# A change to a kernel

A Trainium2 kernel in raw Bass. Each change is traced through the code before it is run; then its result is given, and at the end why.

## The inputs

From the reference program:

~~~python
kernel_name = 'mk_prb_d1_jaxref_r8_6be1d0'
_drawn_inputs = setup_inputs
def setup_inputs(seed: int=0):
    np.random.seed(seed)
    _w = jnp.asarray
    def _L0_attn_setup():
        import jax, jax.numpy as jnp
        import numpy as np
        import math
        HIDDEN = 128
        HEADS = 16
        HEAD_DIM = HIDDEN // HEADS
        B, S = (2, 256)
        def _xavier(key, shape):
            fan_in, fan_out = (shape[1], shape[0])
            limit = math.sqrt(6.0 / (fan_in + fan_out))
            return jax.random.uniform(key, shape, jnp.float32, -limit, limit)
        key = jax.random.key(seed)
        ks = jax.random.split(key, 5)
        x = jax.random.normal(ks[0], (B, S, HIDDEN), jnp.float32)
        Wq = _xavier(ks[1], (HIDDEN, HIDDEN))
        Wk = _xavier(ks[2], (HIDDEN, HIDDEN))
        Wv = _xavier(ks[3], (HIDDEN, HIDDEN))
        Wo = _xavier(ks[4], (HIDDEN, HIDDEN))
        bq = jnp.zeros((HIDDEN,), jnp.float32)
        bk = jnp.zeros((HIDDEN,), jnp.float32)
        bv = jnp.zeros((HIDDEN,), jnp.float32)
        bo = jnp.zeros((HIDDEN,), jnp.float32)
        return {'x': x, 'Wq': Wq, 'bq': bq, 'Wk': Wk, 'bk': bk, 'Wv': Wv, 'bv': bv, 'Wo': Wo, 'bo': bo}
    _L0_attn_in = _L0_attn_setup()
    def _L0_ffn_setup():
        import jax, jax.numpy as jnp
        import numpy as np
        key = jax.random.key(seed)
        k1, k2, k3 = jax.random.split(key, 3)
        B, T, D, E = (4, 256, 128, 8)
        x = jax.random.normal(k1, (B, T, D), dtype=jnp.float32)
        gate_w = jax.random.normal(k2, (E, D), dtype=jnp.float32) * (1.0 / np.sqrt(D))
        bound = float(np.sqrt(6.0 / (D + D)))
        We = jax.random.uniform(k3, (E, D, D), dtype=jnp.float32, minval=-bound, maxval=bound)
        return {'x': x, 'gate_w': gate_w, 'We': We}
    _L0_ffn_in = _L0_ffn_setup()
    _d = {'L0_attn_x': _L0_attn_in['x'], 'L0_attn_Wq': _L0_attn_in['Wq'], 'L0_attn_bq': _L0_attn_in['bq'], 'L0_attn_Wk': _L0_attn_in['Wk'], 'L0_attn_bk': _L0_attn_in['bk'], 'L0_attn_Wv': _L0_attn_in['Wv'], 'L0_attn_bv': _L0_attn_in['bv'], 'L0_attn_Wo': _L0_attn_in['Wo'], 'L0_attn_bo': _L0_attn_in['bo'], 'L0_ffn_gate_w': _L0_ffn_in['gate_w'], 'L0_ffn_We': _L0_ffn_in['We']}
    _x0 = _d['L0_attn_x']
    _d['L0_attn_x'] = jax.random.normal(jax.random.fold_in(jax.random.key(seed), 1), (32, 256, 128), dtype=_x0.dtype)
    del _x0
    return _d
def setup_inputs(seed=0):
    import zlib
    import numpy as np
    out = dict(_drawn_inputs(seed))
    spreads = {'L0_attn_bq': (0.0, 0.582),
     'L0_attn_bk': (0.0, 0.8),
     'L0_attn_bv': (0.0, 0.1),
     'L0_attn_bo': (0.0, 0.1)}
    factors = {}
    for name, (base, spread) in spreads.items():
        noise = np.random.default_rng([zlib.crc32(name.encode()), seed]).standard_normal(out[name].shape)
        drawn = base * np.exp(spread * noise) if base else spread * noise
        out[name] = jnp.asarray(drawn.astype(out[name].dtype))
    for name, factor in factors.items():
        out[name] = (out[name] * factor).astype(out[name].dtype)
    return out
~~~

## The kernel

This version passes the check below. Parts that the changes do not touch are left out, as marked.

~~~python
from contextlib import ExitStack
import concourse.bass as bass
from concourse import mybir
FP32 = mybir.dt.float32
BF16 = mybir.dt.bfloat16
FP32R = mybir.dt.float32r
U32 = mybir.dt.uint32
ALU = mybir.AluOpType
ACT = mybir.ActivationFunctionType
AX = mybir.AxisListType
NSEQ, S, D = 32, 256, 128
H, HD = 16, 8
E = 8
P = 128
QT = S // P
NB = 4
PRE, NXT = 2, 3
PARTS = 3
PART_ROWS = PARTS * HD
MAX_PARTS = 2
MAX_ROW = PARTS * PART_ROWS
ZERO_ROWS = HD
MASK_ROW = MAX_ROW + ZERO_ROWS
STEPS = 3
MASK_ROWS = -(-P // STEPS)
ALL_ROWS = MASK_ROW + MASK_ROWS
HALF = P // 2
HG = 4
NG = H // HG
ITEMS = 3 * NG
LAG = 4
VW = 32
VGRP = 2
OW = HD + 1
VG = D + E
EH = 4
SCALE = float(HD) ** -0.5
EPS = 1e-5
TINY, MASKED, FIRST_STEP = -23, 27, 64
A_STEPS = [2.0 ** (FIRST_STEP - i * (MASKED - TINY)) for i in range(STEPS)]
B_STEPS = [-(2.0 ** (MASKED - FIRST_STEP + i * (MASKED - TINY))) for i in range(STEPS)]
HIGH_BITS = 0xFFFFF000
GAP, TOTAL, GATES, SHARE, WEIGHT = range(1, 6)
SUM_Q0, SUM_Q1, PAIRS, FOURS, RESULT = range(1, 6)
def head(grp, c):
    return (grp // VGRP) * VGRP * HG + c * VGRP + grp % VGRP
def stand_alone(eng, passed):
    eng.sem_inc(passed, 1)
class Seq:
    def __init__(self, i, c):
        self.i, self.c = i, c
    def __add__(self, k):
        return Seq(self.i, self.c + k)
    @property
    def n(self):
        return self.i * NB + self.c
    @property
    def buf(self):
        return self.c % NB
    @property
    def turn(self):
        return self.i + self.c // NB
    @property
    def none(self):
        return isinstance(self.i, int) and self.n < 0
def upto(seq, per=1, k=None, unit=1):
    return 0 if seq.none else (seq.n * per + (per if k is None else k)) * unit
def bass_block(nc, x, wq, wk, bq, bk, wv, bv, wo, bo, gate, we, out):
    ctx = ExitStack()
    with ctx:
        def sb(name, shape, dt=FP32):
            return ctx.enter_context(nc.sbuf_tensor(name, shape, dt))
        def sbs(name, shape, dt=FP32, n=NB):
            return [sb(f"{name}{b}", shape, dt) for b in range(n)]
        def pb(name):
            return ctx.enter_context(nc.psum_tensor(name, [P, 512], FP32))
        def sem(name):
            return ctx.enter_context(nc.semaphore(name))
        def sems(*names):
            return [sem(n) for n in names]
# ... lines 81 to 83 left out
        we_hl = sb("we_hl", [P, 2, E, D], FP32R)
        wvg_sb = sb("wvg_sb", [P, VG])
        wo_sb = sb("wo_sb", [P, D])
        we_sb = sb("we_sb", [P, E, D])
        bv_sb = sb("bv_sb", [P, 1])
        bv_wide = sb("bv_wide", [P, P])
        bias_out = sb("bias_out", [P, D])
        ident = sb("ident", [P, P])
        q_steps = sb("q_steps", [P, P], BF16)
        k_steps = sb("k_steps", [P, P], BF16)
# ... lines 94 to 101 left out
        qstack = sbs("qstack", [P, H, S], BF16)
        kstack = sbs("kstack", [P, H, S], BF16)
# ... lines 104 to 113 left out
        w_high = sb("w_high", [P, E, D])
        parts = sb("parts", [P, 2, PARTS, S], BF16)
        rest = sb("rest", [P, 2, S])
# ... lines 117 to 139 left out
        scoreT_ps = [pb(f"scoreT_ps{b}") for b in range(2)]
        oT_ps = pb("oT_ps")
        m0, m1, m2 = pb("m0"), pb("m1"), pb("m2")
        moe_ps = [m1, m2]
        scratch = [nc.dram_tensor(f"scratch{b}", [3 * PARTS, P, S], BF16, kind="Internal").ap() for b in range(NB)]
        ld_qk, ld_bqk, ld_w, ld_we, ld_bias, pool_const, dve_const, pe_bias, dve_bias = sems(
            "ld_qk", "ld_bqk", "ld_w", "ld_we", "ld_bias", "pool_const", "dve_const", "pe_bias", "dve_bias")
        dve_stack, pool_fill, pool_zero, dve_zero, dve_weights, act_weights = sems(
            "dve_stack", "pool_fill", "pool_zero", "dve_zero", "dve_weights", "act_weights")
        dma_fill = {b: sem(f"dma_fill{b}") for b in range(PRE, NB)}
        dma_first = sem("dma_first")
        pool_steps, ld_zero = sems("pool_steps", "ld_zero")
        dma_x = sems(*(f"dma_x{b}" for b in range(NB)))
        dma_scratch_q, dma_scratch_k = sems("dma_scratch_q", "dma_scratch_k")
        dma_stack = sems(*(f"dma_stack{b}" for b in range(NB)))
        dma_max, dma_out = sems("dma_max", "dma_out")
        dve_stats, dve_mv, pool_eps, pool_rstd, xn_done = sems("dve_stats", "dve_mv", "pool_eps", "pool_rstd", "xn_done")
        pe_xnT, act_xnT, dve_halves, act_high, pool_xb = sems("pe_xnT", "act_xnT", "dve_halves", "act_high", "pool_xb")
        pe_qk, act_part1, dve_rest, act_part2, pool_part3 = sems("pe_qk", "act_part1", "dve_rest", "act_part2", "pool_part3")
        pe_score, dve_max, pe_mT, act_mT, dve_mT = sems("pe_score", "dve_max", "pe_mT", "act_mT", "dve_mT")
        pe_vg, act_v, dve_top, dve_index, dve_hit, act_gate, dve_total, pool_gate = sems(
            "pe_vg", "act_v", "dve_top", "dve_index", "dve_hit", "act_gate", "dve_total", "pool_gate")
        pe_scoreT, act_exp, pe_pv, act_oT = sems("pe_scoreT", "act_exp", "pe_pv", "act_oT")
        pe_moe, dve_lower, act_upper, pool_sum = sems("pe_moe", "dve_lower", "act_upper", "pool_sum")
        pe_o, dve_den, dve_o, pe_oTn, act_oTn, pe_y, dve_out = sems(
            "pe_o", "dve_den", "dve_o", "pe_oTn", "act_oTn", "pe_y", "dve_out")
        dve_passed, pe_passed, sp_passed, pool_passed = sems("dve_passed", "pe_passed", "sp_passed", "pool_passed")
        NSTACK = 6
        NQK, NW, CONSTS = 2, 4, 8
        x_t = x.rearrange("(s q p) d -> s p q d", q=QT, p=P)
        out_t = out.rearrange("(s q p) d -> s p q d", q=QT, p=P)
        def over_slots(slot):
            for s in range(NSEQ + 2):
                slot(Seq(0, s), s)
        def has(s, k):
            return 0 <= s + k < NSEQ
        def behind(t, s, n):
            k = -1 if n >= LAG else -2
            return (t + k, (n - LAG) % ITEMS) if has(s, k) else (None, None)
        block = ctx.enter_context(nc.Block())
        @block.sync
        def _(sp):
            sp.dma_start(x_sb[0][:], x_t[0]).then_inc(dma_x[0], 16)
            sp.dma_start(wqk_sb[:, 0, :], wq).then_inc(ld_qk, 16)
            sp.dma_start(wqk_sb[:, 1, :], wk).then_inc(ld_qk, 16)
            sp.dma_start(x_sb[1][:], x_t[1]).then_inc(dma_x[1], 16)
            sp.dma_start(bqk_sb[:, 0:1], bq.unsqueeze(1)).then_inc(ld_bqk, 16)
            sp.dma_start(bqk_sb[:, 1:2], bk.unsqueeze(1)).then_inc(ld_bqk, 16)
            sp.wait_ge(pool_const, 1)
            for b in range(NB):
# ... lines 190 to 194 left out
            sp.dma_start(wvg_sb[:, D:VG], gate).then_inc(ld_w, 16)
            sp.dma_start(bias_out[:], bo.unsqueeze(0).to_broadcast([P, D])).then_inc(ld_bias, 16)
            sp.dma_start(we_sb[:], we.rearrange("e d m -> d e m")).then_inc(ld_we, 16)
            sp.dma_start(x_sb[3][:], x_t[3]).then_inc(dma_x[3], 16)
            def store(fin):
                sp.wait_ge(dve_out, upto(fin))
                sp.dma_start(out_t[fin.n], out_sb[:]).then_inc(dma_out, 16)
            def stacks(pre, s):
                last = pre + (-NB)
                scr = scratch[pre.buf]
                sp.wait_ge(act_part1, upto(pre))
                sp.wait_ge(act_part2, upto(pre, per=2))
                sp.dma_start(scr[2 * PARTS + 1:].rearrange("a r t -> r a t"), parts[:, 1, 0:PARTS - 1]).then_inc(dma_scratch_k, 16)
                sp.wait_ge(pool_part3, upto(pre, per=2, k=1))
                sp.dma_start(scr[0:PARTS].rearrange("a r t -> r a t"), parts[:, 0]).then_inc(dma_scratch_q, 16)
                sp.wait_ge(pool_part3, upto(pre, per=2))
                sp.dma_start(scr[PARTS + 1:2 * PARTS + 1].rearrange("a r t -> r a t"), parts[:, 1]).then_inc(dma_scratch_k, 16)
                sp.wait_ge(pe_scoreT, upto(last, per=ITEMS))
                sp.wait_ge(pe_score, upto(last, per=ITEMS))
                stand_alone(sp, sp_passed)
                if s < 0:
                    sp.wait_ge(dve_stack, 2 * (s + PRE + 1))
                    sp.wait_ge(ld_zero, 16 * NB)
                rows = scr.rearrange("a (d h) t -> (a d) h t", h=H)
                qs, ks = qstack[pre.buf], kstack[pre.buf]
                def load(heads, sem):
                    sp.wait_ge(dma_scratch_q, upto(pre, unit=16))
                    for r in range(PARTS):
                        n = PART_ROWS + (ZERO_ROWS if r == PARTS - 1 else 0)
                        sp.dma_start(qs[r * PART_ROWS:r * PART_ROWS + n, heads], rows[0:n, heads]).then_inc(sem, 16)
                    sp.wait_ge(dma_scratch_k, upto(pre, per=2, unit=16))
                    for r in range(PARTS):
                        turned = PART_ROWS + ZERO_ROWS + r * HD
                        sp.dma_start(ks[r * PART_ROWS:(r + 1) * PART_ROWS, heads],
                                     rows[turned:turned + PART_ROWS, heads]).then_inc(sem, 16)
                if s == -PRE:
                    load(slice(0, H // 2), dma_first)
                    load(slice(H // 2, H), dma_stack[pre.buf])
                else:
                    load(slice(0, H), dma_stack[pre.buf])
            def slot(t, s):
                if has(s, -3):
                    store(t + (-3))
                if has(s, -1):
                    m = t + (-1)
                    sp.wait_ge(dve_mT, upto(m))
                    for part in range(MAX_PARTS):
                        sp.dma_start(qstack[m.buf][MAX_ROW + part:MAX_ROW + part + 1], mT[:, part]).then_inc(dma_max, 16)
                if has(s, NB):
                    new = t + NB
                    sp.wait_ge(xn_done, upto(t))
                    sp.wait_ge(pool_xb, upto(t))
                    sp.dma_start(x_sb[new.buf][:], x_t[new.n]).then_inc(dma_x[new.buf], 16)
                if has(s, PRE):
                    stacks(t + PRE, s)
            for s in range(-PRE, 0):
                stacks(Seq(0, s + PRE), s)
            for b in range(PRE, NB):
                sp.dma_start(qstack[b][MASK_ROW:ALL_ROWS], qstack[0][MASK_ROW:ALL_ROWS]).then_inc(dma_fill[b], 16)
                sp.dma_start(kstack[b][MAX_ROW:ALL_ROWS], kstack[0][MAX_ROW:ALL_ROWS]).then_inc(dma_fill[b], 16)
            over_slots(slot)
            store(Seq(0, NSEQ - 1))
            sp.wait_ge(dma_out, upto(Seq(0, NSEQ - 1), unit=16))
        @block.gpsimd
        def _(pool):
            g = nc.gpsimd
            def spread(nxt):
                pool.wait_ge(dve_mv, upto(nxt))
                stand_alone(pool, pool_passed)
                g.tensor_scalar(var_eps[:], mv[:, :, 1], 1.0, EPS, ALU.mult, ALU.add).then_inc(pool_eps, 1)
                pool.wait_ge(pool_eps, upto(nxt))
                pool.wait_ge(xn_done, upto(nxt + (-1)))
                stand_alone(pool, pool_passed)
                g.tensor_tensor(rstd[:], var_eps[:], minus_half[:], ALU.pow).then_inc(pool_rstd, 1)
# ... lines 269 to 273 left out
                for q in range(QT):
                    ins = g.tensor_scalar(xn[:, q, :], x_sb[nxt.buf][:, q, :], mv[:, q, 0:1], rstd[:, q:q + 1],
                                          ALU.subtract, ALU.mult)
                ins.then_inc(xn_done, 1)
            def part3(pre):
                for c in range(2):
                    pool.wait_ge(act_part2, upto(pre, per=2, k=c + 1))
                    pool.wait_ge(dma_scratch_q, upto(pre + (-1), unit=16))
                    pool.wait_ge(dma_scratch_k, upto(pre + (-1), per=2, unit=16))
                    g.tensor_tensor(parts[:, c, 2, :], rest[:, c, :], parts[:, c, 1, :], ALU.subtract).then_inc(pool_part3, 1)
            def mask_step(i):
                g.affine_select(out=k_steps[:], in_=k_steps[:], compare_op=ALU.is_gt, fill=B_STEPS[i],
                                base=1 + i - STEPS * MASK_ROW, pattern=[[-1, P]], channel_multiplier=STEPS).then_inc(pool_steps, 1)
                pool.wait_ge(pool_steps, 2 * i + 1)
                g.affine_select(out=q_steps[:], in_=q_steps[:], compare_op=ALU.not_equal, fill=A_STEPS[i],
                                base=STEPS * MASK_ROW - i, pattern=[[1, P]], channel_multiplier=-STEPS).then_inc(pool_steps, 1)
                pool.wait_ge(pool_steps, 2 * i + 2)
            def fill_vaug(b):
                g.memset(vaug[b][:], 0.0).then_inc(pool_zero, 1)
                pool.wait_ge(pool_zero, 1 + b)
                vv = vaug[b][:].rearrange("p q h c -> p (q h c)")
                ins = g.memset(bass.AP(tensor=vv.tensor, offset=vv.offset + HD,
                                       ap=[list(vv.ap[0]), [VGRP * VW, QT * H // VGRP], [VW + OW, VGRP]]), 1.0)
                ins.then_inc(pool_fill, 1)
            def sum_tile(m, q):
                pool.wait_ge(dve_lower, upto(m, per=2, k=q + 1))
                pool.wait_ge(act_upper, upto(m, per=2, k=q + 1))
                g.tensor_tensor(fours[:, :, q, :], lower[:, :, q, :], upper[:, :, q, :], ALU.add).then_inc(pool_sum, 1)
            def gates(t, k):
                if k == GAP:
# ... lines 304 to 317 left out
                if k == WEIGHT:
                    pool.wait_ge(pool_gate, upto(t, per=WEIGHT, k=SHARE))
                    pool.wait_ge(dve_lower, upto(t + (-NB), per=2))
                    pool.wait_ge(act_upper, upto(t + (-NB), per=2))
                    ins = g.tensor_tensor(weight[t.buf][:], share[:, :, 0], share[:, :, 1], ALU.add)
                ins.then_inc(pool_gate, 1)
            def slot(t, s):
                fin = t + (-2)
                for n in range(ITEMS):
                    if n == 0 and has(s, 0):
                        pool.wait_ge(dma_x[t.buf], 16 * (t.turn + 1))
                        if s == 0:
                            pool.wait_ge(dve_bias, 1)
                        g.tensor_tensor(xb[t.buf][:], x_sb[t.buf][:],
                                        bias_out[:].unsqueeze(1).to_broadcast([P, QT, D]), ALU.add).then_inc(pool_xb, 1)
                    if n == 0 and has(s, -2):
                        sum_tile(fin, 1)
                    if n == 1 and has(s, -2):
                        pool.wait_ge(pool_sum, upto(fin, per=RESULT, k=SUM_Q1))
                        g.tensor_tensor(pairs[:], fours[:, 0:2], fours[:, 2:4], ALU.add).then_inc(pool_sum, 1)
                    if n == 2 and has(s, 0):
                        gates(t, GAP)
                    if n == 3 and has(s, -2):
                        pool.wait_ge(pool_sum, upto(fin, per=RESULT, k=PAIRS))
                        g.tensor_tensor(mixed[:], pairs[:, 0], pairs[:, 1], ALU.add).then_inc(pool_sum, 1)
                    if n == 4 and has(s, PRE):
                        part3(t + PRE)
                    if n == 5 and has(s, -2):
                        pool.wait_ge(pool_sum, upto(fin, per=RESULT, k=FOURS))
                        pool.wait_ge(pool_xb, upto(fin))
                        pool.wait_ge(dve_out, upto(fin + (-1)))
                        g.tensor_tensor(res[:], mixed[:], xb[fin.buf][:], ALU.add).then_inc(pool_sum, 1)
                    if n == 5 and has(s, 0):
                        gates(t, TOTAL)
                    if n == 5 and has(s, NXT):
                        normalise(t + NXT)
                    if n == 7 and has(s, 0):
                        gates(t, GATES)
                        gates(t, SHARE)
                        gates(t, WEIGHT)
                    if n == 7 and has(s, -1):
                        sum_tile(t + (-1), 0)
# ... lines 360 to 366 left out
            g.iota(expert_no[:], pattern=[[1, E]], base=0, channel_multiplier=0).then_inc(pool_const, 1)
            g.memset(q_steps[:], 0.0).then_inc(pool_const, 1)
            g.memset(k_steps[:], 0.0).then_inc(pool_const, 1)
            pool.wait_ge(pool_const, CONSTS)
            mask_step(0)
            mask_step(1)
            spread(Seq(0, 0))
            mask_step(2)
            g.affine_select(out=k_steps[:], in_=k_steps[:], compare_op=ALU.is_ge, fill=1.0,
                            base=-MASK_ROW, pattern=[[0, P]], channel_multiplier=1).then_inc(pool_steps, 1)
            fill_vaug(0)
            spread(Seq(0, 1))
            fill_vaug(1)
            part3(Seq(0, 0))
            spread(Seq(0, 2))
            fill_vaug(2)
            part3(Seq(0, 1))
            fill_vaug(3)
            over_slots(slot)
        @block.scalar
        def _(act):
            a = nc.scalar
            def take_exp(f, k):
                grp, j = k // 3, k % 3
                pr = probs[grp]
                act.wait_ge(pe_scoreT, upto(f, per=ITEMS, k=k + 1))
                if j == 0:
                    act.wait_ge(pe_pv, upto(f + (-1), per=NG, k=grp + 1))
                if j < 2:
                    o = pr[:, 0:3:2, 2 * j:2 * j + 2, :].rearrange("p b h c -> p h b c")
# ... lines 397 to 401 left out
            def take_values(t, s):
                act.wait_ge(pe_vg, upto(t))
                act.wait_ge(dve_index, upto(t + (-1)))
                a.copy(logits[:], m1[:, 0:QT * VG].rearrange("p (q c) -> p q c", q=QT)[:, :, D:VG])
                act.wait_ge(pe_pv, upto(t + (-NB), per=NG))
                if s < NB:
                    act.wait_ge(pool_fill, 1 + s)
                for q in range(QT):
                    v = vaug[t.buf][:, q].rearrange("p h c -> p (h c)")
# ... lines 411 to 415 left out
            def part1(pre):
                act.wait_ge(pe_qk, upto(pre))
                act.wait_ge(dma_scratch_q, upto(pre + (-1), unit=16))
                act.wait_ge(dma_scratch_k, upto(pre + (-1), per=2, unit=16))
                for c in range(2):
                    ins = a.activation(parts[:, c, 0, :], m2[:, c * S:(c + 1) * S], ACT.Identity, bias=bqk_sb[:, c:c + 1])
                ins.then_inc(act_part1, 1)
            def part2(pre):
                for c in range(2):
                    act.wait_ge(dve_rest, upto(pre, per=2, k=c + 1))
                    a.copy(parts[:, c, 1, :], rest[:, c, :]).then_inc(act_part2, 1)
            def copy_input(nxt):
                act.wait_ge(pe_xnT, upto(nxt))
                a.copy(xnT[nxt.buf][:], m1[:, 0:S]).then_inc(act_xnT, 1)
            def round_input(nxt):
                act.wait_ge(dve_halves, upto(nxt, per=2, k=1))
                act.wait_ge(pe_moe, upto(nxt + (-NB), per=4))
                a.copy(xnT_hl[nxt.buf][:, 0], xnT_high[:]).then_inc(act_high, 1)
# ... lines 434 to 441 left out
            def slot(t, s):
                mix, fin = t + (-1), t + (-2)
                for n in range(ITEMS):
                    if n == 1 and has(s, 0):
                        take_values(t, s)
                    if n == 1 and has(s, -1):
                        act.wait_ge(pe_mT, upto(mix))
                        act.wait_ge(dma_max, upto(mix + (-1), per=MAX_PARTS, unit=16))
                        a.copy(mT[:, 0], m0[0:H, 0:S]).then_inc(act_mT, 1)
                    if n == 2 and has(s, PRE):
                        part1(t + PRE)
                    if n == 6 and has(s, -2):
                        act.wait_ge(pe_pv, upto(fin, per=NG))
                        act.wait_ge(pe_o, upto(fin + (-1)))
                        a.copy(oT[:].rearrange("p r t -> p (r t)"), oT_ps[:]).then_inc(act_oT, 1)
                    if n == 11 and has(s, NXT):
                        copy_input(t + NXT)
                    if n == 11 and has(s, -1):
                        upper_experts(mix, 1)
                    if n == 11 and has(s, NXT):
                        round_input(t + NXT)
                    f, k = behind(t, s, n)
                    if f:
                        take_exp(f, k)
                    if n == 3 and has(s, PRE):
                        part2(t + PRE)
                    if n == 3 and has(s, 0):
                        act.wait_ge(pool_gate, upto(t, per=WEIGHT, k=GAP))
                        act.wait_ge(pool_gate, upto(t + (-1), per=WEIGHT, k=GATES))
                        a.activation(numer[:, :, 1], gap[:], ACT.Exp).then_inc(act_gate, 1)
                    if n == 5 and has(s, -1):
                        upper_experts(mix, 0)
                    if n == 10 and has(s, -2):
                        act.wait_ge(pe_oTn, upto(fin))
                        act.wait_ge(pe_y, upto(fin + (-1)))
                        a.copy(oTn[:], m0[:, 0:S]).then_inc(act_oTn, 1)
            act.wait_ge(pool_const, 2)
            a.activation(table_load[:], minus_half[:], ACT.Exp)
            act.wait_ge(dve_weights, 1)
            a.copy(wqk_hl[:, 0], w_high[:, 0:2]).then_inc(act_weights, 1)
            for k in range(NXT):
                round_input(Seq(0, k))
                act.wait_ge(dve_halves, upto(Seq(0, k), per=2))
                copy_input(Seq(0, k))
                if k == 0:
                    act.wait_ge(ld_bqk, 16 * 2)
                if k < PRE:
                    part1(Seq(0, k))
                    part2(Seq(0, k))
            act.wait_ge(dve_weights, 3)
            a.copy(we_hl[:, 0], w_high[:]).then_inc(act_weights, 1)
            over_slots(slot)
        @block.vector
        def _(dve):
            v = nc.vector
            def take_max(t, n):
                dve.wait_ge(pe_score, upto(t, per=ITEMS, k=n + 1))
                grp, j = n // 3, n % 3
                if j == 0:
                    o, w = negmax[t.buf][:, 0, head(grp, 0):head(grp, HG - 1) + 1:VGRP], HG
                else:
# ... lines 503 to 506 left out
            def best_experts(t):
                dve.wait_ge(act_v, upto(t))
                dve.wait_ge(pool_gate, upto(t + (-1), per=WEIGHT, k=GAP))
                stand_alone(dve, dve_passed)
                for q in range(QT):
                    ins = v.max(top[:, q, :], logits[:, q, :])
                ins.then_inc(dve_top, 1)
            def best_numbers(t):
                dve.wait_ge(dve_top, upto(t))
                dve.wait_ge(dve_hit, upto(t + (-1)))
                stand_alone(dve, dve_passed)
                for q in range(QT):
                    ins = v.max_index(topi[:, q, :], top[:, q, :], logits[:, q, :])
                ins.then_inc(dve_index, 1)
            def hits(t):
                dve.wait_ge(dve_index, upto(t))
                dve.wait_ge(pool_gate, upto(t + (-1), per=WEIGHT, k=SHARE))
                v.tensor_tensor(hit[:], expert_no[:].unsqueeze(1).unsqueeze(1).to_broadcast([P, QT, 2, E]),
                                topi[:, :, 0:2].unsqueeze(3).to_broadcast([P, QT, 2, E]), ALU.is_equal).then_inc(dve_hit, 1)
            def total(t):
                dve.wait_ge(pool_gate, upto(t, per=WEIGHT, k=TOTAL))
                v.reciprocal(rtotal[:], egap1[:]).then_inc(dve_total, 1)
            def lower_experts(m, q):
                dve.wait_ge(pe_moe, upto(m, per=4, k=2 * q + 1))
                dve.wait_ge(pool_gate, upto(m, per=WEIGHT))
                dve.wait_ge(pool_sum, upto(m + (-1), per=RESULT, k=q + 1))
                v.tensor_tensor(lower[:, :, q, :], m1[:].rearrange("p (e m) -> p e m", e=EH),
                                weight[m.buf][:, q, 0:EH].unsqueeze(2).to_broadcast([P, EH, D]),
                                ALU.mult).then_inc(dve_lower, 1)
            def outputs(first, width):
                o = m0[:, first:QT * S]
                return bass.AP(tensor=o.tensor, offset=o.offset,
                               ap=[list(o.ap[0]), [VW, QT * H // VGRP], [OW, VGRP], [1, width]])
            def high_half(full, high):
                return v.tensor_scalar(high.bitcast(U32), full.bitcast(U32), HIGH_BITS, None, ALU.bitwise_and)
            def low_half(full, high, low):
                return v.tensor_tensor(low, full, high, ALU.subtract)
            def halve_input(nxt, s):
                if s < 0:
                    dve.wait_ge(pe_xnT, upto(nxt))
                else:
                    dve.wait_ge(act_xnT, upto(nxt))
                dve.wait_ge(act_high, upto(nxt + (-1)))
                high_half(m1[:, 0:S], xnT_high[:]).then_inc(dve_halves, 1)
                dve.wait_ge(dve_halves, upto(nxt, per=2, k=1))
                dve.wait_ge(pe_moe, upto(nxt + (-NB), per=4))
                low_half(m1[:, 0:S], xnT_high[:], xnT_hl[nxt.buf][:, 1]).then_inc(dve_halves, 1)
            def measure(nxt):
                dve.wait_ge(dma_x[nxt.buf], 16 * (nxt.turn + 1))
                dve.wait_ge(dve_mv, upto(nxt + (-1)))
                stand_alone(dve, dve_passed)
                for q in range(QT):
                    ins = v.bn_stats(stats[:, q, :], x_sb[nxt.buf][:, q, :])
                ins.then_inc(dve_stats, 1)
            def moments(nxt):
                dve.wait_ge(dve_stats, upto(nxt))
                dve.wait_ge(xn_done, upto(nxt + (-1)))
                stand_alone(dve, dve_passed)
                for q in range(QT):
                    ins = v.bn_aggr(mv[:, q, :], stats[:, q, :])
                ins.then_inc(dve_mv, 1)
            def take_rest(pre):
                dve.wait_ge(act_part1, upto(pre))
                dve.wait_ge(pool_part3, upto(pre + (-1), per=2))
                for c in range(2):
                    v.scalar_tensor_tensor(rest[:, c, :], m2[:, c * S:(c + 1) * S], bqk_sb[:, c:c + 1],
                                           parts[:, c, 0, :], ALU.add, ALU.subtract).then_inc(dve_rest, 1)
            def slot(t, s):
                mix, fin = t + (-1), t + (-2)
                for n in range(ITEMS):
                    if has(s, 0):
                        take_max(t, n)
                    if n == 1 and has(s, NXT):
                        measure(t + NXT)
                    if n == 1 and has(s, -1):
                        dve.wait_ge(act_mT, upto(mix))
                        v.tensor_tensor(mT[:, 1], m0[0:H, 0:S], mT[:, 0], ALU.subtract).then_inc(dve_mT, 1)
                    if n == 2 and has(s, NXT):
                        moments(t + NXT)
                    if n == 2 and has(s, 0):
                        best_experts(t)
                    if n == 2 and has(s, PRE):
                        take_rest(t + PRE)
                    if n == 4 and has(s, 0):
                        best_numbers(t)
                    if n == 5 and has(s, 0):
                        hits(t)
                    if n == 6 and has(s, -1):
                        lower_experts(mix, 0)
                    if n == 6 and has(s, 0):
                        total(t)
                    if n == 8 and has(s, -2):
                        dve.wait_ge(pe_o, upto(fin))
                        ins = v.reciprocal(rden[:].rearrange("p q (c j) -> p (q c) j", j=VGRP), outputs(HD, 1)[:, :, :, 0])
                        ins.then_inc(dve_den, 1)
                    if n == 9 and has(s, -2):
                        dve.wait_ge(dve_den, upto(fin))
                        dve.wait_ge(pe_oTn, upto(fin + (-1)))
                        ins = v.tensor_tensor(o_sb[:].rearrange("p q (c j d) -> p (q c) j d", j=VGRP, d=HD), outputs(0, HD),
                                              rden[:].rearrange("p q (c j) -> p (q c) j", j=VGRP).unsqueeze(3).to_broadcast(
                                                  [P, QT * H // VGRP, VGRP, HD]), ALU.mult)
                        ins.then_inc(dve_o, 1)
                    if n == 9 and has(s, -1):
                        lower_experts(mix, 1)
                    if n == 11 and has(s, NXT):
                        halve_input(t + NXT, s)
                    if n == 11 and has(s, -2):
                        dve.wait_ge(pe_y, upto(fin))
                        dve.wait_ge(pool_sum, upto(fin, per=RESULT))
                        dve.wait_ge(dma_out, upto(fin + (-1), unit=16))
                        v.tensor_tensor(out_sb[:].rearrange("p q d -> p (q d)"), m0[:, 0:S],
                                        res[:].rearrange("p q d -> p (q d)"), ALU.add).then_inc(dve_out, 1)
            def first_normalised(nxt):
                dve.wait_ge(pool_rstd, upto(nxt))
                dve.wait_ge(pe_xnT, upto(nxt + (-1)))
                stand_alone(dve, dve_passed)
                for q in range(QT):
                    ins = v.tensor_scalar(xn[:, q, :], x_sb[nxt.buf][:, q, :], mv[:, q, 0:1], rstd[:, q:q + 1],
                                          ALU.subtract, ALU.mult)
                ins.then_inc(xn_done, 1)
            def fill_stack(stack, steps):
                v.tensor_copy(stack[HALF:P].rearrange("p h (q t) -> p (h q) t", q=QT),
                              steps[HALF:P].unsqueeze(1).to_broadcast([HALF, H * QT, P])).then_inc(dve_stack, 1)
            v.memset(bv_wide[:], 0.0).then_inc(dve_zero, 1)
            measure(Seq(0, 0))
            moments(Seq(0, 0))
            dve.wait_ge(ld_qk, 16 * NQK)
            high_half(wqk_sb[:], w_high[:, 0:2]).then_inc(dve_weights, 1)
            dve.wait_ge(dve_weights, 1)
            low_half(wqk_sb[:], w_high[:, 0:2], wqk_hl[:, 1]).then_inc(dve_weights, 1)
            first_normalised(Seq(0, 0))
            measure(Seq(0, 1))
            moments(Seq(0, 1))
            halve_input(Seq(0, 0), -3)
            dve.wait_ge(pool_const, CONSTS)
            dve.wait_ge(pool_steps, 2 * STEPS + 1)
            fill_stack(qstack[0], q_steps)
            first_normalised(Seq(0, 1))
            fill_stack(kstack[0], k_steps)
            dve.wait_ge(ld_bqk, 16 * 2)
            take_rest(Seq(0, 0))
            measure(Seq(0, 2))
            moments(Seq(0, 2))
            halve_input(Seq(0, 1), -2)
            dve.wait_ge(ld_w, 16 * NW)
            dve.wait_ge(dve_zero, 1)
            v.tensor_scalar(bv_wide[:], bv_wide[:], bv_sb[:], None, ALU.add).then_inc(dve_const, 1)
            first_normalised(Seq(0, 2))
            take_rest(Seq(0, 1))
            fill_stack(qstack[1], q_steps)
            fill_stack(kstack[1], k_steps)
            halve_input(Seq(0, 2), -1)
            dve.wait_ge(pe_bias, 1)
            dve.wait_ge(ld_bias, 16)
            v.tensor_tensor(bias_out[:], bias_out[:], m0[:, 0:D], ALU.add).then_inc(dve_bias, 1)
            dve.wait_ge(ld_we, 16)
            dve.wait_ge(act_weights, 1)
            high_half(we_sb[:], w_high[:]).then_inc(dve_weights, 1)
            dve.wait_ge(dve_weights, 3)
            low_half(we_sb[:], w_high[:], we_hl[:, 1]).then_inc(dve_weights, 1)
            over_slots(slot)
        @block.tensor
        def _(pe):
            tn = nc.tensor
            def by_halves(o, high, low, other_high, other_low):
                for first, l, r in ((True, high, other_high), (False, high, other_low), (False, low, other_high)):
                    ins = tn.matmul(o, l, r, start=first, stop=l is low)
                return ins
            def score_item(t, s, n):
                grp, j = n // 3, n % 3
                if n >= 2:
                    pe.wait_ge(dve_max, upto(t, per=ITEMS, k=n - 1))
                else:
                    pe.wait_ge(dve_max, upto(t + (-1), per=ITEMS, k=ITEMS + n - 1))
                if n == 0 and s == 0:
                    pe.wait_ge(dma_first, 16 * NSTACK)
                if n == (ITEMS // 2 if s == 0 else 0):
                    pe.wait_ge(dma_stack[t.buf], 16 * NSTACK * (t.turn + 1))
                if n == 0 and PRE <= s < NB:
                    pe.wait_ge(dma_fill[t.buf], 16 * 2)
                ps = score_ps[n % 2][:]
                qs, ks = qstack[t.buf], kstack[t.buf]
                if j == 0:
                    for c in range(HG):
                        h = head(grp, c)
                        ins = tn.matmul(ps[:, c * P:(c + 1) * P], qs[0:ALL_ROWS, h, 0:P], ks[0:ALL_ROWS, h, 0:P],
                                        start=True, stop=True)
                else:
                    for c in range(2):
                        h = head(grp, 2 * (j - 1) + c)
                        for q, top in ((0, MAX_ROW), (1, ALL_ROWS)):
                            ins = tn.matmul(ps[:, c * S + q * P:c * S + (q + 1) * P], qs[0:top, h, P:S],
                                            ks[0:top, h, q * P:(q + 1) * P], start=True, stop=True)
                ins.then_inc(pe_score, 1)
            def scoreT_item(f, n):
# ... lines 702 to 706 left out
                if n == 0:
                    pe.wait_ge(dma_max, upto(f, per=MAX_PARTS, unit=16))
                ps = scoreT_ps[n % 2][:]
                qs, ks = qstack[f.buf], kstack[f.buf]
# ... lines 711 to 738 left out
            def experts(m, d):
                q, up = d // 2, d % 2
                cols = slice(q * P, (q + 1) * P)
                by_halves(moe_ps[up][:], xnT_hl[m.buf][:, 0, cols], xnT_hl[m.buf][:, 1, cols],
                          *(we_hl[:, a, EH * up:EH * (up + 1), :].rearrange("p e m -> p (e m)") for a in range(2))
                          ).then_inc(pe_moe, 1)
            def turn_input(nxt):
                pe.wait_ge(xn_done, upto(nxt))
                for q in range(QT):
                    ins = tn.transpose(m1[:, q * P:(q + 1) * P], xn[:, q, :], ident[:])
                ins.then_inc(pe_xnT, 1)
            def project(pre):
                pe.wait_ge(dve_rest, upto(pre + (-1), per=2))
                pe.wait_ge(dve_halves, upto(pre, per=2))
                pe.wait_ge(act_high, upto(pre))
                for c in range(2):
                    ins = by_halves(m2[:, c * S:(c + 1) * S], wqk_hl[:, 0, c], wqk_hl[:, 1, c],
                                    xnT_hl[pre.buf][:, 0], xnT_hl[pre.buf][:, 1])
                ins.then_inc(pe_qk, 1)
            def slot(t, s):
                pre, mix, fin = t + PRE, t + (-1), t + (-2)
                for n in range(ITEMS):
                    f, k = behind(t, s, n)
                    if has(s, 0):
                        score_item(t, s, n)
                    if n == 1 and has(s, 0):
                        if has(s, PRE):
                            pe.wait_ge(dve_halves, upto(pre, per=2))
                        else:
                            pe.wait_ge(dve_lower, upto(fin, per=2))
                        for q in range(QT):
                            ins = tn.matmul(m1[:, q * VG:(q + 1) * VG], xnT[t.buf][:, q * P:(q + 1) * P], wvg_sb[:],
                                            start=True, stop=True)
                        ins.then_inc(pe_vg, 1)
                    if n == 1 and has(s, -1):
                        pe.wait_ge(dve_max, upto(mix, per=ITEMS))
                        if s == 1:
                            pe.wait_ge(dve_bias, 1)
                        pe.wait_ge(dve_out, upto(fin + (-1)))
                        for q in range(QT):
# ... lines 779 to 790 left out
                    if n == 4 and has(s, -1):
                        if s == 1:
                            pe.wait_ge(dve_weights, 4)
                            pe.wait_ge(act_weights, 2)
                        if has(s, 0):
                            pe.wait_ge(act_v, upto(t))
# ... lines 797 to 799 left out
                        if has(s, PRE):
                            pe.wait_ge(dve_rest, upto(pre, per=2))
                        else:
                            pe.wait_ge(act_upper, upto(fin, per=2))
# ... lines 804 to 842 left out
            pe.wait_ge(pool_const, 5)
            turn_input(Seq(0, 0))
            pe.wait_ge(dve_weights, 2)
            pe.wait_ge(act_weights, 1)
            project(Seq(0, 0))
            pe.wait_ge(act_xnT, 1)
            pe.wait_ge(dve_halves, 2)
            turn_input(Seq(0, 1))
            project(Seq(0, 1))
            pe.wait_ge(ld_w, 16 * NW)
            pe.wait_ge(dve_const, 1)
            tn.matmul(m0[:, 0:D], bv_wide[:], wo_sb[:], start=True, stop=True).then_inc(pe_bias, 1)
            pe.wait_ge(act_xnT, 2)
            pe.wait_ge(dve_halves, 4)
            turn_input(Seq(0, 2))
            pe.wait_ge(act_xnT, 3)
            over_slots(slot)
def kernel(L0_attn_x, L0_attn_Wq, L0_attn_bq, L0_attn_Wk, L0_attn_bk, L0_attn_Wv, L0_attn_bv,
           L0_attn_Wo, L0_attn_bo, L0_ffn_gate_w, L0_ffn_We):
    import numpy as np
    import concourse.bacc as bacc
    from concourse.bass_utils import run_bass_kernel_spmd
    def by_feature(w):
        w = np.asarray(w)
        return np.swapaxes(w.reshape((H, HD) + w.shape[1:]), 0, 1).reshape(w.shape)
    host = {
        "x": np.asarray(L0_attn_x).reshape(NSEQ * S, D),
        "wq": by_feature(L0_attn_Wq).T, "wk": by_feature(L0_attn_Wk).T,
        "bq": by_feature(L0_attn_bq), "bk": by_feature(L0_attn_bk),
        "wv": np.asarray(L0_attn_Wv).T, "bv": np.asarray(L0_attn_bv),
        "wo": np.asarray(L0_attn_Wo).T, "bo": np.asarray(L0_attn_bo),
        "gate": np.asarray(L0_ffn_gate_w).T, "we": np.asarray(L0_ffn_We),
    }
    nc = bacc.Bacc("TRN2", target_bir_lowering=False, num_devices=1)
    arrays, args = {}, {}
    for name, a in host.items():
        arrays[f"in_{name}"] = np.ascontiguousarray(a)
        args[name] = nc.dram_tensor(f"in_{name}", a.shape, FP32, kind="ExternalInput").ap()
    out = nc.dram_tensor("out", (NSEQ * S, D), FP32, kind="ExternalOutput").ap()
    bass_block(nc, out=out, **args)
    r = run_bass_kernel_spmd(nc, [arrays], core_ids=[0])
    return r.results[0]["out"].reshape(NSEQ, S, D)
~~~

## The check

Each version is built for the chip and then run in the instruction-level simulator with its race detector on. The run must end, and the outputs must be finite and agree with the reference within bounds. A version can fail by a data race, a semaphore race, a deadlock, NaN or inf, wrong values, a read of memory that it has not written, or a refusal by the build. The simulator fills memory that was never written with NaN and refuses most reads of bytes that still belong to an earlier tile.

## Change 1, to the kernel above

~~~diff
--- before.py
+++ after.py
@@ -146,7 +146,6 @@
             "ld_qk", "ld_bqk", "ld_w", "ld_we", "ld_bias", "pool_const", "dve_const", "pe_bias", "dve_bias")
         dve_stack, pool_fill, pool_zero, dve_zero, dve_weights, act_weights = sems(
             "dve_stack", "pool_fill", "pool_zero", "dve_zero", "dve_weights", "act_weights")
-        dma_fill = {b: sem(f"dma_fill{b}") for b in range(PRE, NB)}
         dma_first = sem("dma_first")
         pool_steps, ld_zero = sems("pool_steps", "ld_zero")
         dma_x = sems(*(f"dma_x{b}" for b in range(NB)))
@@ -155,7 +154,7 @@
         dma_max, dma_out = sems("dma_max", "dma_out")
         dve_stats, dve_mv, pool_eps, pool_rstd, xn_done = sems("dve_stats", "dve_mv", "pool_eps", "pool_rstd", "xn_done")
         pe_xnT, act_xnT, dve_halves, act_high, pool_xb = sems("pe_xnT", "act_xnT", "dve_halves", "act_high", "pool_xb")
-        pe_qk, act_part1, dve_rest, act_part2, pool_part3 = sems("pe_qk", "act_part1", "dve_rest", "act_part2", "pool_part3")
+        pe_qk, act_part1, dve_rest, act_part2, part3_done = sems("pe_qk", "act_part1", "dve_rest", "act_part2", "part3_done")
         pe_score, dve_max, pe_mT, act_mT, dve_mT = sems("pe_score", "dve_max", "pe_mT", "act_mT", "dve_mT")
         pe_vg, act_v, dve_top, dve_index, dve_hit, act_gate, dve_total, pool_gate = sems(
             "pe_vg", "act_v", "dve_top", "dve_index", "dve_hit", "act_gate", "dve_total", "pool_gate")
@@ -168,9 +167,11 @@
         NQK, NW, CONSTS = 2, 4, 8
         x_t = x.rearrange("(s q p) d -> s p q d", q=QT, p=P)
         out_t = out.rearrange("(s q p) d -> s p q d", q=QT, p=P)
-        def over_slots(slot):
+        def over_slots(slot, between=None):
             for s in range(NSEQ + 2):
                 slot(Seq(0, s), s)
+                if between:
+                    between(s)
         def has(s, k):
             return 0 <= s + k < NSEQ
         def behind(t, s, n):
@@ -205,14 +206,14 @@
                 sp.wait_ge(act_part1, upto(pre))
                 sp.wait_ge(act_part2, upto(pre, per=2))
                 sp.dma_start(scr[2 * PARTS + 1:].rearrange("a r t -> r a t"), parts[:, 1, 0:PARTS - 1]).then_inc(dma_scratch_k, 16)
-                sp.wait_ge(pool_part3, upto(pre, per=2, k=1))
+                sp.wait_ge(part3_done, upto(pre, per=2, k=1))
                 sp.dma_start(scr[0:PARTS].rearrange("a r t -> r a t"), parts[:, 0]).then_inc(dma_scratch_q, 16)
-                sp.wait_ge(pool_part3, upto(pre, per=2))
+                sp.wait_ge(part3_done, upto(pre, per=2))
                 sp.dma_start(scr[PARTS + 1:2 * PARTS + 1].rearrange("a r t -> r a t"), parts[:, 1]).then_inc(dma_scratch_k, 16)
                 sp.wait_ge(pe_scoreT, upto(last, per=ITEMS))
                 sp.wait_ge(pe_score, upto(last, per=ITEMS))
                 stand_alone(sp, sp_passed)
-                if s < 0:
+                if s + PRE < NB:
                     sp.wait_ge(dve_stack, 2 * (s + PRE + 1))
                     sp.wait_ge(ld_zero, 16 * NB)
                 rows = scr.rearrange("a (d h) t -> (a d) h t", h=H)
@@ -249,9 +250,6 @@
                     stacks(t + PRE, s)
             for s in range(-PRE, 0):
                 stacks(Seq(0, s + PRE), s)
-            for b in range(PRE, NB):
-                sp.dma_start(qstack[b][MASK_ROW:ALL_ROWS], qstack[0][MASK_ROW:ALL_ROWS]).then_inc(dma_fill[b], 16)
-                sp.dma_start(kstack[b][MAX_ROW:ALL_ROWS], kstack[0][MAX_ROW:ALL_ROWS]).then_inc(dma_fill[b], 16)
             over_slots(slot)
             store(Seq(0, NSEQ - 1))
             sp.wait_ge(dma_out, upto(Seq(0, NSEQ - 1), unit=16))
@@ -280,7 +278,7 @@
                     pool.wait_ge(act_part2, upto(pre, per=2, k=c + 1))
                     pool.wait_ge(dma_scratch_q, upto(pre + (-1), unit=16))
                     pool.wait_ge(dma_scratch_k, upto(pre + (-1), per=2, unit=16))
-                    g.tensor_tensor(parts[:, c, 2, :], rest[:, c, :], parts[:, c, 1, :], ALU.subtract).then_inc(pool_part3, 1)
+                    g.tensor_tensor(parts[:, c, 2, :], rest[:, c, :], parts[:, c, 1, :], ALU.subtract).then_inc(part3_done, 1)
             def mask_step(i):
                 g.affine_select(out=k_steps[:], in_=k_steps[:], compare_op=ALU.is_gt, fill=B_STEPS[i],
                                 base=1 + i - STEPS * MASK_ROW, pattern=[[-1, P]], channel_multiplier=STEPS).then_inc(pool_steps, 1)
@@ -377,10 +375,8 @@
             fill_vaug(0)
             spread(Seq(0, 1))
             fill_vaug(1)
-            part3(Seq(0, 0))
             spread(Seq(0, 2))
             fill_vaug(2)
-            part3(Seq(0, 1))
             fill_vaug(3)
             over_slots(slot)
         @block.scalar
@@ -488,9 +484,11 @@
                 if k < PRE:
                     part1(Seq(0, k))
                     part2(Seq(0, k))
-            act.wait_ge(dve_weights, 3)
-            a.copy(we_hl[:, 0], w_high[:]).then_inc(act_weights, 1)
-            over_slots(slot)
+            def between(s):
+                if s == 0:
+                    act.wait_ge(dve_weights, 3)
+                    a.copy(we_hl[:, 0], w_high[:]).then_inc(act_weights, 1)
+            over_slots(slot, between)
         @block.vector
         def _(dve):
             v = nc.vector
@@ -567,7 +565,7 @@
                 ins.then_inc(dve_mv, 1)
             def take_rest(pre):
                 dve.wait_ge(act_part1, upto(pre))
-                dve.wait_ge(pool_part3, upto(pre + (-1), per=2))
+                dve.wait_ge(part3_done, upto(pre + (-1), per=2))
                 for c in range(2):
                     v.scalar_tensor_tensor(rest[:, c, :], m2[:, c * S:(c + 1) * S], bqk_sb[:, c:c + 1],
                                            parts[:, c, 0, :], ALU.add, ALU.subtract).then_inc(dve_rest, 1)
@@ -624,9 +622,19 @@
                     ins = v.tensor_scalar(xn[:, q, :], x_sb[nxt.buf][:, q, :], mv[:, q, 0:1], rstd[:, q:q + 1],
                                           ALU.subtract, ALU.mult)
                 ins.then_inc(xn_done, 1)
+            def first_part3(pre):
+                for c in range(2):
+                    dve.wait_ge(act_part2, upto(pre, per=2, k=c + 1))
+                    dve.wait_ge(dma_scratch_q, upto(pre + (-1), unit=16))
+                    dve.wait_ge(dma_scratch_k, upto(pre + (-1), per=2, unit=16))
+                    stand_alone(dve, dve_passed)
+                    v.tensor_tensor(parts[:, c, 2, :], rest[:, c, :], parts[:, c, 1, :], ALU.subtract).then_inc(part3_done, 1)
             def fill_stack(stack, steps):
                 v.tensor_copy(stack[HALF:P].rearrange("p h (q t) -> p (h q) t", q=QT),
                               steps[HALF:P].unsqueeze(1).to_broadcast([HALF, H * QT, P])).then_inc(dve_stack, 1)
+            def fill_stacks(b):
+                fill_stack(qstack[b], q_steps)
+                fill_stack(kstack[b], k_steps)
             v.memset(bv_wide[:], 0.0).then_inc(dve_zero, 1)
             measure(Seq(0, 0))
             moments(Seq(0, 0))
@@ -638,33 +646,37 @@
             measure(Seq(0, 1))
             moments(Seq(0, 1))
             halve_input(Seq(0, 0), -3)
+            first_normalised(Seq(0, 1))
+            measure(Seq(0, 2))
+            moments(Seq(0, 2))
+            dve.wait_ge(ld_bqk, 16 * 2)
+            take_rest(Seq(0, 0))
+            first_part3(Seq(0, 0))
+            halve_input(Seq(0, 1), -2)
             dve.wait_ge(pool_const, CONSTS)
             dve.wait_ge(pool_steps, 2 * STEPS + 1)
-            fill_stack(qstack[0], q_steps)
-            first_normalised(Seq(0, 1))
-            fill_stack(kstack[0], k_steps)
-            dve.wait_ge(ld_bqk, 16 * 2)
-            take_rest(Seq(0, 0))
-            measure(Seq(0, 2))
-            moments(Seq(0, 2))
-            halve_input(Seq(0, 1), -2)
+            fill_stacks(0)
+            first_normalised(Seq(0, 2))
+            take_rest(Seq(0, 1))
+            first_part3(Seq(0, 1))
+            halve_input(Seq(0, 2), -1)
             dve.wait_ge(ld_w, 16 * NW)
             dve.wait_ge(dve_zero, 1)
             v.tensor_scalar(bv_wide[:], bv_wide[:], bv_sb[:], None, ALU.add).then_inc(dve_const, 1)
-            first_normalised(Seq(0, 2))
-            take_rest(Seq(0, 1))
-            fill_stack(qstack[1], q_steps)
-            fill_stack(kstack[1], k_steps)
-            halve_input(Seq(0, 2), -1)
+            fill_stacks(1)
             dve.wait_ge(pe_bias, 1)
             dve.wait_ge(ld_bias, 16)
             v.tensor_tensor(bias_out[:], bias_out[:], m0[:, 0:D], ALU.add).then_inc(dve_bias, 1)
-            dve.wait_ge(ld_we, 16)
-            dve.wait_ge(act_weights, 1)
-            high_half(we_sb[:], w_high[:]).then_inc(dve_weights, 1)
-            dve.wait_ge(dve_weights, 3)
-            low_half(we_sb[:], w_high[:], we_hl[:, 1]).then_inc(dve_weights, 1)
-            over_slots(slot)
+            def between(s):
+                if s == 0:
+                    dve.wait_ge(ld_we, 16)
+                    dve.wait_ge(act_weights, 1)
+                    high_half(we_sb[:], w_high[:]).then_inc(dve_weights, 1)
+                    dve.wait_ge(dve_weights, 3)
+                    low_half(we_sb[:], w_high[:], we_hl[:, 1]).then_inc(dve_weights, 1)
+                if s < PRE:
+                    fill_stacks(s + PRE)
+            over_slots(slot, between)
         @block.tensor
         def _(pe):
             tn = nc.tensor
@@ -682,8 +694,6 @@
                     pe.wait_ge(dma_first, 16 * NSTACK)
                 if n == (ITEMS // 2 if s == 0 else 0):
                     pe.wait_ge(dma_stack[t.buf], 16 * NSTACK * (t.turn + 1))
-                if n == 0 and PRE <= s < NB:
-                    pe.wait_ge(dma_fill[t.buf], 16 * 2)
                 ps = score_ps[n % 2][:]
                 qs, ks = qstack[t.buf], kstack[t.buf]
                 if j == 0:
@@ -762,6 +772,8 @@
                     if has(s, 0):
                         score_item(t, s, n)
                     if n == 1 and has(s, 0):
+                        if s == 0:
+                            pe.wait_ge(act_xnT, NXT)
                         if has(s, PRE):
                             pe.wait_ge(dve_halves, upto(pre, per=2))
                         else:
@@ -849,13 +861,12 @@
             pe.wait_ge(dve_halves, 2)
             turn_input(Seq(0, 1))
             project(Seq(0, 1))
+            pe.wait_ge(act_xnT, 2)
+            pe.wait_ge(dve_halves, 4)
+            turn_input(Seq(0, 2))
             pe.wait_ge(ld_w, 16 * NW)
             pe.wait_ge(dve_const, 1)
             tn.matmul(m0[:, 0:D], bv_wide[:], wo_sb[:], start=True, stop=True).then_inc(pe_bias, 1)
-            pe.wait_ge(act_xnT, 2)
-            pe.wait_ge(dve_halves, 4)
-            turn_input(Seq(0, 2))
-            pe.wait_ge(act_xnT, 3)
             over_slots(slot)
 def kernel(L0_attn_x, L0_attn_Wq, L0_attn_bq, L0_attn_Wk, L0_attn_bk, L0_attn_Wv, L0_attn_bv,
            L0_attn_Wo, L0_attn_bo, L0_ffn_gate_w, L0_ffn_We):
~~~

### Trace

1. Hunks in diff order.
- `dma_fill` is dropped. `pool_part3` becomes `part3_done`.
- `over_slots` gains an optional `between(s)`, called after each slot.
- SP `stacks`: the renamed waits, and `if s < 0` becomes `if s + PRE < NB`. The fill DMAs for stacks 2 and 3 are removed.
- Pool: `part3(Seq(0, 0))` and `part3(Seq(0, 1))` leave the prologue.
- ACT: the `we_hl[:, 0]` copy moves after slot 0.
- DVE: new `first_part3` and `fill_stacks`, and a reordered prologue. The `we_sb` split moves after slot 0, and stacks 2 and 3 are filled after slots 0 and 1.
- PE: the `dma_fill` wait is removed, `act_xnT >= NXT` moves to slot 0 n=1, and `turn_input(Seq(0, 2))` goes before the bias matmul (banks m1, m0).

2. Who counts on `part3_done`? DVE adds 2 for sequence 0 and 2 for sequence 1, and Pool adds from sequence 2 on. Could Pool's first increment come before DVE's fourth? Pool's `part3(2)` waits `act_part2 >= 5`. That needs `dve_rest >= 5`, and `take_rest(2)` first waits `part3_done >= upto(1, per=2) = 4`. The producers are therefore ordered. SP waits 1, 2, 3, 4 for the first two sequences, all met by DVE in queue order, then 5 and 6 by Pool.

3. Data of `first_part3(0)`. It reads `rest[:, c]`, written by DVE, and `parts[:, c, 1]`, written by ACT. `act_part2 >= c+1` covers both, because ACT itself waited `dve_rest >= c+1`. The scratch waits are 0 for sequence 0. For sequence 1 they are 16 and 32, so the DMAs that read the old `parts` have landed. SP's early k store reads only `parts[:, 1, 0:2]`, disjoint from index 2. The operands are fp32 and bf16 in SBUF, both starting at partition 0, which is legal on VectorE.

4. Is overwriting `rest` and `parts` safe? `take_rest(1)` waits `part3_done >= 2`, so both reads of `rest` by `first_part3(0)` are complete. ACT's reads were awaited through `act_part2 >= 2`. `part2(1)` overwrites `parts[:, c, 1]` only after `dve_rest >= 3`, which follows that same wait. `part1(1)` waits for both scratch transfers. All three are closed.

5. DVE prologue, followed for a cycle.
- `first_normalised(1)` needs `pool_rstd >= 2` and `pe_xnT >= 1`. Pool reaches `spread(1)` after the masks and `fill_vaug(0)`, needing of DVE only `dve_mv >= 2` and `xn_done >= 1`, both earlier.
- `measure(2)` needs the load of x 2. Its issue line is left out. The printed SP prologue waits only `pool_const >= 1` there, and DVE does not feed that.
- `moments(2)` needs `xn_done >= 2`, just produced. Pool's reads of the old `mv` are complete, since `pool_rstd >= 2` was awaited.
- `take_rest(0)` needs `act_part1 >= 1`: `project(0)` needs `dve_halves >= 2`, given by the earlier `halve_input(0)`.
- `first_part3(0)` waits on ACT `part2(0)`, which waits only for `dve_rest`.
- `halve_input(1)` needs `pe_xnT >= 2`: `turn_input(1)` follows `project(0)` and `xn_done >= 2`.
No cycle up to here.

6. The prologue continued. `fill_stacks(0)` needs `pool_steps >= 7`. Pool's mask work waits only `spread(0)`, with `dve_mv >= 1`. `first_normalised(2)` needs `pool_rstd >= 3`; `spread(2)` needs `dve_mv >= 3` and `xn_done >= 2`, both past, and Pool no longer stops at part3. `take_rest(1)` needs `act_part1 >= 2`. ACT `part1(1)` needs `pe_qk >= 2` and scratch 16/32. SP issues those stores before its `dve_stack >= 2` wait. `first_part3(1)` and `halve_input(2)` follow; the latter needs `pe_xnT >= 3`, and PE now runs `turn_input(2)` before it waits `dve_const`. With the old PE order this would stall, since `dve_const` comes after `halve_input(2)`; the moved lines break that cycle.

7. Bank m1 with the moved wait. `turn_input(2)` writes m1 after `act_xnT >= 2` and `dve_halves >= 4`, so the readers of sequence 1 are done. The next printed writer is the value/gate matmul at slot 0 n=1, after `act_xnT >= 3` and `dve_halves >= 6`. Slot 0 n=0 only touches `score_ps`. ACT's m1 read follows both halves by `dve_halves >= upto(k, per=2)` in its prologue, so no two engines share the bank. In m0 the bias matmul is read by DVE after `pe_bias`, and PE's m0 work at s=1 keeps `dve_bias >= 1`.

8. Do stacks 2 and 3 have bytes before PE reads them? At s=0, SP waits `dve_stack >= 2*(0+2+1) = 6`, reached only when `fill_stacks(2)` ends. At s=1 it waits 8, after `fill_stacks(3)`. At s=2 the test is 4 < 4, false, and buffer 0 is already filled. The fill writes rows 64..127. The loads then overwrite q rows 64..79 and k rows 64..71, ordered behind it. K rows 72..79 hold 1.0 from `k_steps`, and rows 80..122 hold the mask. PE waits `dma_stack[2] >= 96`, whose DMAs were issued after the fill, so the dropped `dma_fill` wait is covered. The max rows 72, 73 are stored later by SP.

9. Can the late fills deadlock slot 0? SP issues the x 4 load and the scratch stores before it blocks at `dve_stack >= 6`. DVE slot 0 needs scores of sequence 0 (stack 0, issued in the prologue), `act_part1 >= 3`, and x 3 with its normalisation. None lies behind SP's block. Scratch for sequence 2 needs `part3_done >= 6` from Pool slot 0 n=4, after DVE's `take_rest(2)` at n=2. Slot 0 finishes, then the fill runs.

10. Slot 1. SP issues `dma_max` for sequence 0 and x 5 before blocking at 8. DVE slot 1 needs scores of sequence 1, `act_mT`, and `pe_moe` of sequence 0. PE's scoreT of 0 needs `dma_max >= 32`, already issued by SP. `measure(4)` needs x 4, issued in slot 0. `part1(3)` needs the scratch of 2, issued before the first block. Nothing waits on stack 3 yet, so no cycle forms. A middle slot such as s=10 and the last, 33, run with no `between` work.

11. Expert weights. After slot 0, DVE waits `ld_we` and `act_weights >= 1`, writes `w_high` (count 3), then `we_hl[:, 1]` (4). ACT, after its own slot 0, waits 3 and copies (`act_weights` 2). ACT slot 0 needs `dve_halves >= 7`, given by DVE slot 0 n=11 before the split, so there is no circle. PE waits 4 and 2 at s=1 n=4; `halve_input(4)` needs `pe_moe >= 4`, later in that slot. The call sites of `experts` are left out; ACT's first use of their result is s=1 n=5 and DVE's is n=6, consistent with that gate.

12. Names. Printed code has no remaining `dma_fill` or `pool_part3`. Left-out parts of gates, normalise, scoreT_item, take_exp, take_max, take_values and upper_experts cannot be checked. No buffer grows.

13. Weighing. No printed wait is left without a producer, and no reordered access is unordered. The riskiest new access is PE's read of the mask rows of stacks 2 and 3 filled by DVE mid-loop; `sp.wait_ge(dve_stack, 2 * (s + PRE + 1))` under `if s + PRE < NB` closes it through `dma_stack`. The second is the two-engine count `part3_done`, closed by the wait in `take_rest`. The forecast is a pass.

Verdict before the run: it passes the check (chance of passing: 88 in 100).

### Result

The version passed the check. It also gave the right result on a Trainium2 chip.

## Why change 1 passed

A near version deadlocked:

~~~text
DeadlockException: Deadlock detected!
simulate(): machine quiescent with 36 timeline(s) still parked — deadlock:
  core 0 I-121: parked on SemWait { wait: SyncWait { sync_type: semaphore, id: 139, ant_name: Some("pool_xb"), wait_mode: sem_ge_imm, wait_value: Some(1), wait_reg: None }, receive_overhead_ns: 0 }
  core 0 I-2623: parked on SemWait { wait: SyncWait { sync_type: semaphore, id: 157, ant_name: Some("pool_gate"), wait_mode: sem_ge_imm, wait_value: Some(1), wait_reg: None }, receive_overhead_ns: 4 }
[cut]
~~~

From that version to this one:

~~~diff
--- before.py
+++ after.py
@@ -665,9 +665,9 @@
             v.tensor_scalar(bv_wide[:], bv_wide[:], bv_sb[:], None, ALU.add).then_inc(dve_const, 1)
             fill_stacks(1)
+            dve.wait_ge(pe_bias, 1)
+            dve.wait_ge(ld_bias, 16)
+            v.tensor_tensor(bias_out[:], bias_out[:], m0[:, 0:D], ALU.add).then_inc(dve_bias, 1)
             def between(s):
                 if s == 0:
-                    dve.wait_ge(pe_bias, 1)
-                    dve.wait_ge(ld_bias, 16)
-                    v.tensor_tensor(bias_out[:], bias_out[:], m0[:, 0:D], ALU.add).then_inc(dve_bias, 1)
                     dve.wait_ge(ld_we, 16)
                     dve.wait_ge(act_weights, 1)
~~~

Delaying DVE startup work until after slot 0 is safe only if DVE can finish slot 0 without anything that waits for the delayed results. The bias sum fails that test. Pool, at n == 0 of slot 0, runs `pool.wait_ge(dve_bias, 1)` before it makes `xb` and increments `pool_xb`. DVE, in the same slot, runs `total(t)`, which waits `pool_gate` >= 2.

This version keeps `v.tensor_tensor(bias_out[:], bias_out[:], m0[:, 0:D], ALU.add).then_inc(dve_bias, 1)` ahead of `over_slots(slot, between)`, so Pool can pass.

The near version put it in `between(0)`. DVE could reach it only after slot 0, whose `total` needed Pool's gates, and Pool stood at `dve_bias`. The message shows both consequences: `pool_xb` below 1 (I-121, likely SP before the load of x 4) and `pool_gate` below 1 (I-2623, likely ACT before the Exp of `gap`).

The delayed expert split is different: PE first asks for `dve_weights` 4 and `act_weights` 2 at s == 1. The delayed stack fills hold SP at `dve_stack` 6 and 8, and PE first needs those stacks in slots 2 and 3. The rule, that a producer must not stand behind a wait that needs its consumer, comes from the code; the message confirms it.

The trace in hindsight. The forecast was right, but the closest risk was not closed. Step 7 names only PE's `dve_bias` wait at s=1, and no step takes up Pool's wait at slot 0. Step 9 lists what DVE slot 0 needs without `pool_gate`, passes over SP's `pool_xb` wait before x 4, and then asserts "Slot 0 finishes". Steps 8, 9 and 11 do close the stack and weight delays.
Step 6 is false in "Pool's mask work waits only `spread(0)`": it also waits `pool_const` >= 8 and its own `pool_steps` counts.
Step 5 rests partly on the left-out load of x 2, and step 11 on left-out `experts` call sites; the pass settles both for the simulator, and the correct chip result agrees.

To carry over. When startup work moves behind the first loop slot of an engine, list every engine's waits on its semaphore inside that slot, and check that the slot can end on the moving engine without them.
